# A change to a kernel

A Trainium2 kernel in raw Bass. Each change is traced through the code before it is run; then its result is given, and at the end why.

## The inputs

From the reference program:

~~~python
kernel_name = 'mk_seq_postln_d2_jaxref_r8_2b206b'
~~~

The reference program's inputs, by name, type and shape:

~~~text
L0_attn_x: float32 [32, 256, 128]
L0_attn_Q: float32 [16, 64, 128]
L0_attn_K: float32 [16, 64, 128]
L0_attn_VO: float32 [16, 128, 128]
L0_ffn_router_w: float32 [64, 128]
L0_ffn_w_gate: float32 [64, 128, 96]
L0_ffn_w_up: float32 [64, 128, 96]
L0_ffn_w_down: float32 [64, 96, 128]
L0_ffn_ws_gate_up: float32 [128, 192]
L0_ffn_ws_down: float32 [96, 128]
L1_attn_Wqkv: float32 [384, 128]
L1_attn_Wout: float32 [128, 128]
L1_attn_bout: float32 [128]
L1_ffn_w1_w: float32 [512, 128]
L1_ffn_w1_s: float32 [512]
L1_ffn_w2_w: float32 [512, 128]
L1_ffn_w2_s: float32 [512]
L1_ffn_h1_w: float32 [512, 512]
L1_ffn_h1_s: float32 [512]
L1_ffn_h2_w: float32 [512, 512]
L1_ffn_h2_s: float32 [512]
L1_ffn_w3_w: float32 [128, 512]
L1_ffn_w3_s: float32 [128]
~~~

## The kernel

This version passes the check below. Parts that the changes do not touch are left out, as marked.

~~~python
from contextlib import ExitStack
import numpy as np
import concourse.bass as bass
from concourse import mybir
F32 = mybir.dt.float32
F32R = mybir.dt.float32r
BF16 = mybir.dt.bfloat16
I32 = mybir.dt.int32
ALU = mybir.AluOpType
ACT = mybir.ActivationFunctionType
AX = mybir.AxisListType
P = 128
# ... lines 13 to 20 left out
class Signal:
    def __init__(self, nc, ctx, name, per=1, credit=0):
        self.sem = ctx.enter_context(nc.semaphore(name))
        self.per = per
        self.credit = credit
    def value(self, b, k=1):
        return b * self.per + (k + self.credit)
def wait(engine, signal, b, k=1):
    v = signal.value(b, k)
    if isinstance(v, int) and v <= 0:
        return
    engine.wait_ge(signal.sem, v)
def wait_alone(engine, signal, b, k, constants):
    engine.wait_ge(constants.sem, 5)
    wait(engine, signal, b, k)
class Order:
    def __init__(self, nc, ctx, engine, name, per):
        self.done = Signal(nc, ctx, name, per)
# ... lines 39 to 46 left out
    def end(self):
        assert self.n == self.done.per, (self.n, self.done.per)
def interleave(attention, mid, ffn, a, b, c, more):
    for pos in range(POSITIONS):
# ... lines 51 to 64 left out
def pipeline(engine, attention, mid, ffn, n):
    interleave(attention, mid, ffn, 1, 0, None, True)
    interleave(attention, mid, ffn, 2, 1, 0, True)
    with engine.Fori(3, n - 1) as i:
        interleave(attention, mid, ffn, i, i - 1, i - 2, True)
    interleave(attention, mid, ffn, n - 1, n - 2, n - 3, False)
    interleave(attention, mid, ffn, None, n - 1, n - 2, False)
    interleave(attention, mid, ffn, None, None, n - 1, False)
def build(nc, A):
# ... lines 74 to 80 stand in the diff
    HP = H // 2
    TC = T // P
    assert (T, D, H, E, FX, TC, HP, KB) == (256, 128, 16, 64, 96, 2, 8, 4)
    GROUPS = E // 4
    PAIRS = E // 2
    with ExitStack() as ctx:
        def sb(name, shape, dt=F32):
            return ctx.enter_context(nc.sbuf_tensor(name, shape, dt))
        def bank(name):
            return ctx.enter_context(nc.psum_tensor(name, [P, 512], F32))
        def sig(name, per=1, credit=0):
            return Signal(nc, ctx, name, per, credit)
# ... lines 93 to 105 left out
        for name, cols in (("w1", DH), ("w2", DH), ("h1", KB * DH), ("h2", KB * DH),
                           ("wsgu", 2 * FX), ("wq", D), ("wkv", 2 * D)):
            w_split[name] = (sb(name + "h", [P, cols], F32R), sb(name + "l", [P, cols], F32R))
        w3 = sb("w3", [P, KB, D])
        wsd = sb("wsd", [FX, D])
        wout = sb("wout", [P, D])
        rw = sb("rw", [P, E])
# ... lines 113 to 123 left out
        before = sb("before", [P, P], BF16)
# ... lines 125 to 129 left out
        FF = sb("FF", [P, 3, KB * T])
        a1, a2, a3 = FF[:, 0, :], FF[:, 1, :], FF[:, 2, :]
        a1h, a1l = sb("a1h", [P, KB * T], F32R)[:], sb("a1l", [P, KB * T], F32R)[:]
# ... lines 133 to 143 left out
        x1T, x2T, x3T = sb("x1T", [P, T]), sb("x2T", [P, T]), sb("x3T", [P, T])
        x1h, x1l = sb("x1h", [P, T], F32R), sb("x1l", [P, T], F32R)
# ... lines 146 to 148 left out
        rest = sb("rest", [P, TC, E])
        mask = sb("mask", [P, TC, E], BF16)
        negmax = sb("negmax", [P, TC])
        ew = sb("ew", [P, TC, E])
        wm = sb("wm", [P, TC, E])
        wsum = sb("wsum", [P, TC])
        wrec = sb("wrec", [P, TC])
        place = sb("place", [P, TC, E])
        coef = sb("coef", [P, TC, E])
        taken = sb("taken", [P, E])
        live = sb("live", [P, E])
        livemax = sb("livemax", [P, 1])
        flag = sb("flag", [P, 1], I32)
        sth = sb("sth", [FX, T])
        st = sb("st", [FX, T])
        hs = sb("hs", [FX, T])
        kparts = sb("kparts", [P, 4, TC, D])
        kmin, kmax, ke, kf = (kparts[:, i, :, :] for i in range(4))
        qmin, qmax, qe, qf = (sb(n, [P, T]) for n in ("qmin", "qmax", "qe", "qf"))
        vt = sb("vt", [P, TC, D + 1])
        G1 = D // HEAD_DIM1
        kvz = sb("kvz", [P, D + G1])
        den = sb("den", [P, TC, G1])
        dinv = sb("dinv", [P, TC, G1])
# ... lines 173 to 184 stand in the diff
        O = [bank("O0"), bank("O1")]
        M = bank("M")
        F = bank("F")
        x_ld, xT_ld = sig("x_ld", 16), sig("xT_ld", 16)
        xh_sb, xl_sb = sig("xh_sb"), sig("xl_sb")
        y_ps, yh_sb, yl_sb = sig("y_ps", HP), sig("yh_sb", HP), sig("yl_sb", HP)
        g_ps, negm_sb = sig("g_ps", 2 * HP), sig("negm_sb", 2 * HP)
        s_ps, ex_sb = sig("s_ps", 2 * HP), sig("ex_sb", 2 * HP)
        v_ps, v_sb = sig("v_ps", 8), sig("v_sb", 8)
        av_ps, comb = sig("av_ps", H), sig("comb", H)
        stats_sb, var_sb, veps_sb, rstd_sb = (
            [sig(f"{name}{n}") for n in range(4)] for name in ("stats_sb", "var_sb", "veps_sb", "rstd_sb"))
        x1_sb, x1T_ps, x1T_sb, x1h_sb, x1l_sb = (sig(n) for n in ("x1_sb", "x1T_ps", "x1T_sb", "x1h_sb", "x1l_sb"))
        logits_ps, mask_sb, ew_sb = sig("logits_ps"), sig("mask_sb"), sig("ew_sb")
        sgu_ps, sth_sb, hs_sb, sd_ps = sig("sgu_ps"), sig("sth_sb"), sig("hs_sb"), sig("sd_ps")
        cum_ps, coef_sb = sig("cum_ps"), sig("coef_sb")
        x2_sb, x2T_ps, x2h_sb, x2l_sb, x2b_sb = (sig(n) for n in ("x2_sb", "x2T_ps", "x2h_sb", "x2l_sb", "x2b_sb"))
        moe_read = sig("moe_read")
        kv_ps, q_ps, kvm_sb, qm_sb, kve_sb, qe_sb, kf_sb, qf_sb = (
            sig(n) for n in ("kv_ps", "q_ps", "kvm_sb", "qm_sb", "kve_sb", "qe_sb", "kf_sb", "qf_sb"))
        kvp_ps, kvz_sb, nd_ps, o1_sb, oT_ps, oT_sb, wo_ps = (
            sig(n) for n in ("kvp_ps", "kvz_sb", "nd_ps", "o1_sb", "oT_ps", "oT_sb", "wo_ps"))
        wo_read = sig("wo_read")
        x3_sb, x3T_ps, x3h_sb, x3l_sb = (sig(n) for n in ("x3_sb", "x3T_ps", "x3h_sb", "x3l_sb"))
        w12_ps, fth_sb, a1_sb, a1h_sb, a1l_sb = (sig(n, KB) for n in ("w12_ps", "fth_sb", "a1_sb", "a1h_sb", "a1l_sb"))
# ... lines 210 to 220 stand in the diff
        small_ld, qk_ld = sig("small_ld"), sig("qk_ld")
        vo_ld = [sig(f"vo_ld{i}") for i in range(4)]
        split_ld = [sig(f"split_ld{i}") for i in range(4)]
        vo_split = sig("vo_split")
        a_ps, ah_sb, al_sb = sig("a_ps"), sig("ah_sb"), sig("al_sb")
        split_hi, split_lo = sig("split_hi"), sig("split_lo")
# ... lines 227 to 231 left out
        PIECES = [(name, c, min(PIECE, w_split[name][0].shape[1] - c))
                  for name in ("wsgu", "wkv", "wq", "w1", "w2", "h1", "h2")
                  for c in range(0, w_split[name][0].shape[1], PIECE)]
# ... lines 235 to 239 left out
        inexact_sb, low_ps, low_sb, inexact_sum_sb = (sig(n) for n in ("inexact_sb", "low_ps", "low_sb", "inexact_sum_sb"))
        block = ctx.enter_context(nc.Block())
        @block.sync
        def _(sp):
            sp.dma_start(q_in, A["q"]).then_inc(qk_ld.sem, 16)
            sp.dma_start(k_in, A["k"]).then_inc(qk_ld.sem, 16)
            sp.dma_start(xT_in[:], A["xT"][0]).then_inc(xT_ld.sem, 16)
            sp.dma_start(x_res[:], A["x"][0].rearrange("(c p) d -> p c d", p=P)).then_inc(x_ld.sem, 16)
            for i in range(4):
                sp.dma_start(stage_in[:, i, :], A["vo"][:, i * PIECE:(i + 1) * PIECE]).then_inc(vo_ld[i].sem, 16)
            for name, tile in SMALL:
                sp.dma_start(tile, A[name]).then_inc(small_ld.sem, 16)
            for name, tile in ROWS:
                sp.dma_start(tile[:], A[name].partition_broadcast(P)).then_inc(small_ld.sem, 16)
            for n, (name, c, w) in enumerate(PIECES):
                if n < 4:
                    sp.wait_ge(vo_split.sem, n + 1)
                else:
                    sp.wait_ge(split_lo.sem, n - 3)
                sp.dma_start(stage_in[:, n % 4, 0:w], A[name][:, c:c + w]).then_inc(split_ld[n % 4].sem, 16)
            def experts_in(b):
                wait_alone(sp, coef_sb, b, 1, const_sb)
                on = sp.value_load(flag[0:1, 0:1], min_val=0, max_val=1)
# ... lines 263 to 276 stand in the diff
                    return ap[b]
                return ap[bass.ds(b, 1)].rearrange("a p d -> (a p) d")
            def step(a, b, c, more):
                if a is not None and more:
                    wait(sp, xl_sb, a)
                    sp.dma_start(xT_in[:], rows(A["xT"], a + 1)).then_inc(xT_ld.sem, 16)
                if b is not None:
                    experts_in(b)
                if a is not None and more:
                    wait(sp, comb, a, 1)
                    sp.dma_start(x_res[:], rows(A["x"], a + 1).rearrange("(c p) d -> p c d", p=P)).then_inc(x_ld.sem, 16)
                if c is not None:
                    wait(sp, yout_sb, c)
                    sp.dma_start(rows(A["out"], c).rearrange("(c p) d -> p c d", p=P), yout[:]).then_inc(out_st.sem, 16)
# ... lines 291 to 293 left out
            with sp.Fori(3, NB - 1) as i:
# ... lines 295 to 298 left out
            wait(sp, out_st, NB - 1, 16)
        @block.gpsimd
        def _(pool):
# ... lines 302 to 308 left out
            for tile, src in ((ident, ones), (ident_bf, ones_bf)):
                nc.gpsimd.affine_select(out=tile[:], in_=src[:], compare_op=ALU.is_equal, fill=0.0, base=0,
                                        pattern=[[-1, P]], channel_multiplier=1).then_inc(const_sb.sem, 1)
            nc.gpsimd.affine_select(out=before[:], in_=ones_bf[:], compare_op=ALU.is_gt, fill=0.0, base=0,
                                    pattern=[[1, P]], channel_multiplier=-1).then_inc(const_sb.sem, 1)
            grid = headmask[:].rearrange("p (g e) -> p g e", e=HEAD_DIM1)
            steps = [[-HEAD_DIM1, P // HEAD_DIM1], [0, HEAD_DIM1]]
            nc.gpsimd.affine_select(out=grid, in_=ones[:].rearrange("p (g e) -> p g e", e=HEAD_DIM1),
                                    compare_op=ALU.is_ge, fill=0.0, base=0, pattern=steps,
                                    channel_multiplier=1).then_inc(const_sb.sem, 1)
            pool.wait_ge(const_sb.sem, 4)
            nc.gpsimd.affine_select(out=grid, in_=grid, compare_op=ALU.is_ge, fill=0.0, base=HEAD_DIM1 - 1,
                                    pattern=[[HEAD_DIM1, P // HEAD_DIM1], [0, HEAD_DIM1]],
                                    channel_multiplier=-1).then_inc(const_sb.sem, 1)
# ... lines 323 to 326 left out
                                        ALU.subtract).then_inc(split_lo.sem, 1)
            def inverse_std(b, n):
                wait(pool, var_sb[n], b)
                nc.gpsimd.tensor_tensor(veps[:, n, :], mv[:, n, :, 1], ln_eps[:], ALU.add).then_inc(veps_sb[n].sem, 1)
                wait(pool, veps_sb[n], b)
                nc.gpsimd.tensor_tensor(rstd[:, n, :], veps[:, n, :], minus_half[:], ALU.pow)\
# ... lines 333 to 338 stand in the diff
                elif pos == 3:
                    wait(pool, ew_sb, b)
                    wait(pool, mask_sb, b)
                    nc.gpsimd.tensor_tensor(wm[:], ew[:], mask[:], ALU.mult).then_inc(wm_sb.sem, 1)
                elif pos == 2:
# ... lines 344 to 349 stand in the diff
                    low(x2l[:], x2T[:], x2h[:], x2l_sb)
                    for c in range(TC):
                        ins = nc.gpsimd.tensor_tensor(x2b[:, c, :], x2[:, c, :], bout[:], ALU.add)
                    ins.then_inc(x2b_sb.sem, 1)
                elif pos == 11:
                    wait(pool, kve_sb, b)
# ... lines 356 to 361 left out
            def ffn(c, pos):
                if pos == 1:
                    wait(pool, x3h_sb, c)
                    low(x3l[:], x3T[:], x3h[:], x3l_sb)
                elif 2 <= pos < 2 + KB:
                    t = slice((pos - 2) * T, (pos - 1) * T)
                    wait(pool, a1h_sb, c, pos - 1)
                    low(a1l[:, t], a1[:, t], a1h[:, t], a1l_sb)
                elif pos in (6, 7):
                    t = slice((pos - 6) * 512, (pos - 5) * 512)
                    wait(pool, a2h_sb, c, pos - 5)
                    low(a2l[:, t], a2[:, t], a2h[:, t], a2l_sb)
                elif pos == 13:
                    wait(pool, w3_read, c)
                    nc.gpsimd.tensor_tensor(res_ffn[:], res_ffn[:], x3[:], ALU.add).then_inc(res_ffn_sb.sem, 1)
                elif pos == 14:
# ... lines 378 to 383 stand in the diff
        @block.tensor
        def _(pe):
            mm = nc.tensor.matmul
            def three(out, wh, wl, mh, ml):
                mm(out, wh, mh, start=True, stop=False)
                mm(out, wh, ml, start=False, stop=False)
                return mm(out, wl, mh, start=False, stop=True)
            pe.sem_inc(rT_ps.sem, rT_ps.credit)
            pe.sem_inc(rd_ps.sem, rd_ps.credit)
            pe.wait_ge(qk_ld.sem, 32)
            for n in range(4):
                if n >= 2:
                    pe.wait_ge(al_sb.sem, n - 1)
                for j in range(4):
                    h = 4 * n + j
                    ins = mm(S[n % 2][:, j * D:(j + 1) * D], q_in[:, h * D:(h + 1) * D], k_in[:, h * D:(h + 1) * D],
                             start=True, stop=True)
                ins.then_inc(a_ps.sem, 1)
            def y(a, p):
                wait(pe, yl_sb, a, p)
                for j in range(2):
                    w = slice((2 * p + j) * D, (2 * p + j + 1) * D)
                    ins = three(Y[:, j * T:(j + 1) * T], Ah[:, w], Al[:, w], xh[:], xl[:])
                ins.then_inc(y_ps.sem, 1)
            def guard(a, p, tc):
                wait(pe, yh_sb, a, p + 1)
                wait(pe, negm_sb, a, 2 * p + tc)
                for j in range(2):
                    c = j * T + tc * P
                    ins = mm(G[:, j * T:(j + 1) * T], yh[:, p % 2, c:c + P], xh[:], start=True, stop=True)
                ins.then_inc(g_ps.sem, 1)
            def scores(a, p, uc):
# ... lines 416 to 422 left out
                u = slice(uc * P, (uc + 1) * P)
                mm(S[uc][:], xh[:, u], yh[:, p % 2, :], start=True, stop=False)
                mm(S[uc][:], xh[:, u], yl[:, p % 2, :], start=False, stop=False)
                mm(S[uc][:], xl[:, u], yh[:, p % 2, :], start=False, stop=False)
            def minus_max(a, p, uc):
                if uc == 0:
                    wait(pe, negm_sb, a, 2 * p + 2)
                for j in range(2):
                    for tc in range(TC):
                        c = j * T + tc * P
                        ins = mm(S[uc][:, c:c + P], negm[:, p % 2, tc, j:j + 1].to_broadcast([P, P]), ident_bf[:],
                                 start=False, stop=(j == 1 and tc == TC - 1))
                ins.then_inc(s_ps.sem, 1)
            def v_piece(a, n):
# ... lines 437 to 443 left out
                u = slice(uc * P, (uc + 1) * P)
                w = slice(nb * 512, (nb + 1) * 512)
                three((S + O)[n % 4][:], xh[:, u], xl[:, u], VOh[:, w], VOl[:, w]).then_inc(v_ps.sem, 1)
            def weigh(a, p):
# ... lines 448 to 450 left out
                for j in range(2):
# ... lines 452 to 454 left out
                    for tc in range(TC):
                        c = j * T + tc * P
                        for uc in range(TC):
                            ins = mm(O[j][:, tc * T:tc * T + D + 1], Ex[:, p % 2, uc, c:c + P], V[:, uc, h, :],
# ... lines 459 to 493 left out
                    ins = nc.tensor.transpose(out[:, c * P:(c + 1) * P], src[:, c, :], ident[:])
                return ins
            def experts(b):
                on = pe.value_load(flag[0:1, 0:1], min_val=0, max_val=1)
                with pe.If(on > 0):
                    if isinstance(b, int) and b == NB - 1:
# ... lines 500 to 554 stand in the diff
                    wait(pe, wo_read, b, 0)
                    turn(M, x1).then_inc(x1T_ps.sem, 1)
                elif pos == 1:
                    wait(pe, x1h_sb, b)
                    for c in range(TC):
                        ins = mm(M[:, c * E:(c + 1) * E], x1T[:, c * P:(c + 1) * P], rw[:], start=True, stop=True)
                    ins.then_inc(logits_ps.sem, 1)
                elif pos == 3:
# ... lines 563 to 565 left out
                    for n in range(2):
                        w = slice(n * FX, (n + 1) * FX)
                        ins = three(M[0:FX, n * T:(n + 1) * T], wh[:, w], wl[:, w], x1h[:], x1l[:])
                    ins.then_inc(sgu_ps.sem, 1)
                elif pos == 5:
                    wait(pe, hs_sb, b)
                    m0, m1 = mask[:, 0, :], mask[:, 1, :]
                    mm(M[:, 0:E], before[:], m0, start=True, stop=True)
                    mm(M[:, E:2 * E], before[:], m1, start=True, stop=False)
                    mm(M[:, E:2 * E], ones_bf[:], m0, start=False, stop=True)
                    mm(M[:, 2 * E:3 * E], ones_bf[:], m0, start=True, stop=False)
                    mm(M[:, 2 * E:3 * E], ones_bf[:], m1, start=False, stop=True).then_inc(cum_ps.sem, 1)
                elif pos == 6:
                    wait(pe, coef_sb, b)
                    for c in range(TC):
                        ins = mm(M[:, c * P:(c + 1) * P], hs[:, c * P:(c + 1) * P], wsd[:], start=(c == 0),
                                 stop=False, skip_group_check=True)
                    ins.then_inc(sd_ps.sem, 1)
                elif pos == 7:
                    wait_alone(pe, coef_sb, b, 1, const_sb)
                    experts(b)
                elif pos == 9:
                    wait(pe, x2_sb, b)
                    turn(M, x2).then_inc(x2T_ps.sem, 1)
                elif pos == 10:
                    wait(pe, x2l_sb, b)
                    wh, wl = w_split["wkv"]
                    for c in range(TC):
                        t = slice(c * P, (c + 1) * P)
                        ins = three(M[:, c * 2 * D:(c + 1) * 2 * D], x2h[:, t], x2l[:, t], wh[:], wl[:])
                    ins.then_inc(kv_ps.sem, 1)
                elif pos == 11:
                    wait(pe, kvm_sb, b)
                    wh, wl = w_split["wq"]
                    three(M[:, 0:T], wh[:], wl[:], x2h[:], x2l[:]).then_inc(q_ps.sem, 1)
                elif pos == 12:
                    wait(pe, kf_sb, b)
                    wait(pe, qm_sb, b)
                    for c in range(TC):
                        ins = mm(M[:, 0:D + 1], kf[:, c, :], vt[:, c, :], start=(c == 0), stop=(c == TC - 1))
                    ins.then_inc(kvp_ps.sem, 1)
                elif pos == 13:
                    wait(pe, kvz_sb, b)
                    wait(pe, qf_sb, b)
                    for c in range(TC):
                        ins = mm(M[:, c * 2 * D:c * 2 * D + D + G1], qf[:, c * P:(c + 1) * P], kvz[:], start=True,
                                 stop=True)
                    ins.then_inc(nd_ps.sem, 1)
                elif pos == 14:
                    wait(pe, o1_sb, b)
                    turn(M, o1).then_inc(oT_ps.sem, 1)
                elif pos == 15:
                    wait(pe, oT_sb, b)
                    for c in range(TC):
                        ins = mm(M[:, c * D:(c + 1) * D], oT[:, c * P:(c + 1) * P], wout[:], start=True, stop=True)
                    ins.then_inc(wo_ps.sem, 1)
            def ffn_products(c, pos, low):
# ... lines 623 to 626 left out
                elif 1 <= pos < 1 + KB:
# ... lines 628 to 632 left out
                    for out, name in ((F[:, 0:T], "w1"), (F[:, T:2 * T], "w2")):
                        wh, wl = w_split[name]
                        w = slice(j * P, (j + 1) * P)
                        if low:
                            ins = three(out, wh[:, w], wl[:, w], x3h[:], x3l[:])
                        else:
                            mm(out, wh[:, w], x3h[:], start=True, stop=False)
                            ins = mm(out, wh[:, w], x3l[:], start=False, stop=True)
                    ins.then_inc(w12_ps.sem, 1)
                elif pos in (5, 6, 8, 9):
# ... lines 643 to 654 left out
                    for j in range(2):
                        for kb in range(KB):
                            w = slice(kb * DH + (2 * n + j) * P, kb * DH + (2 * n + j + 1) * P)
                            t = slice(kb * T, (kb + 1) * T)
# ... lines 659 to 661 left out
                            mm(o, wh[:, w], mh[:, t], start=(kb == 0), stop=False)
                            if low:
                                mm(o, wl[:, w], mh[:, t], start=False, stop=False)
                            ins = mm(o, wh[:, w], ml[:, t], start=False, stop=(kb == KB - 1))
                    ins.then_inc(done.sem, 1)
                elif pos == 12:
                    wait(pe, a3_sb, c, 2)
                    for t in range(TC):
                        for kb in range(KB):
                            ins = mm(F[:, t * D:(t + 1) * D], a3[:, kb * T + t * P:kb * T + (t + 1) * P], w3[:, kb, :],
# ... lines 672 to 675 left out
            pe.wait_ge(const_sb.sem, 5)
# ... lines 677 to 680 left out
            for n in range(FFN_PIECES):
                ins = mm(M[:], ones_bf[:], inexact[:, n * PIECE:(n + 1) * PIECE], start=(n == 0),
# ... lines 683 to 685 left out
            low_on = pe.value_load(low_flag[0:1, 0:1], min_val=0, max_val=1)
            with pe.If(low_on > 0):
                pipeline(pe, attention, mid, lambda c, pos: ffn_products(c, pos, True), NB)
            with pe.Else():
                pipeline(pe, attention, mid, lambda c, pos: ffn_products(c, pos, False), NB)
        @block.scalar
        def _(act):
            act_do = nc.scalar.activation
            act.sem_inc(rhT_sb.sem, rhT_sb.credit)
            for n in range(4):
                act.wait_ge(a_ps.sem, n + 1)
                act_do(Ah[:, n * 512:(n + 1) * 512], S[n % 2][:], ACT.Copy).then_inc(ah_sb.sem, 1)
            act.wait_ge(xT_ld.sem, 16)
            act_do(xh[:], xT_in[:], ACT.Copy).then_inc(xh_sb.sem, 1)
            def y_high(a, p):
                wait(act, y_ps, a, p + 1)
                wait(act, s_ps, a, 2 * p - 2)
                act_do(yh[:, p % 2, :], Y[:], ACT.Copy).then_inc(yh_sb.sem, 1)
            def v_copy(a, n):
# ... lines 705 to 708 left out
                act_do(V[:, uc, 4 * nb:4 * nb + 4, 0:D], (S + O)[n % 4][:].rearrange("p (h d) -> p h d", d=D), ACT.Copy)\
                    .then_inc(v_sb.sem, 1)
            LATE = 4
            def exponentials(a, p):
                for uc in range(TC):
                    wait(act, s_ps, a, 2 * p + uc + 1)
                    wait(act, av_ps, a, 2 * p - 2)
                    act_do(Ex[:, p % 2, uc, :], S[uc][:], ACT.Exp, scale=SCALE).then_inc(ex_sb.sem, 1)
            def attention(part, a, p, more, between):
# ... lines 718 to 729 left out
                elif part == "values":
# ... lines 731 to 738 left out
                    if p == HP - 1 and more:
                        wait(act, xT_ld, a + 1, 16)
                        wait(act, s_ps, a, 2 * HP)
                        act_do(xh[:], xT_in[:], ACT.Copy).then_inc(xh_sb.sem, 1)
                else:
                    between()
# ... lines 745 to 750 stand in the diff
                        for c in range(TC):
                            wait(act, rgu_ps, b, q * 2 + c + 1)
# ... lines 753 to 778 stand in the diff
            def mid(b, pos):
                if pos == 1:
                    wait(act, x1T_ps, b)
                    halves(x1T[:], x1h[:], x1h_sb)
                elif pos == 3:
                    wait(act, mask_sb, b)
                    for c in range(TC):
                        ins = act_do(ew[:, c, :], M[:, c * E:(c + 1) * E], ACT.Exp, bias=negmax[:, c:c + 1])
                    ins.then_inc(ew_sb.sem, 1)
                elif pos == 4:
                    wait(act, sgu_ps, b)
                    act_do(sth[:], M[0:FX, 0:T], ACT.Tanh, scale=0.5).then_inc(sth_sb.sem, 1)
                elif pos == 8:
                    wait_alone(act, coef_sb, b, 1, const_sb)
                    experts(b)
# ... lines 794 to 796 left out
                elif pos == 11:
                    wait(act, kv_ps, b)
                    kv = M[:].rearrange("p (c n) -> p c n", c=TC)
                    act_do(kmin, kv[:, :, 0:D], ACT.Relu, scale=-1.0)
                    act_do(kmax, kv[:, :, 0:D], ACT.Relu)
                    act_do(vt[:, :, 0:D], kv[:, :, D:2 * D], ACT.Copy).then_inc(kvm_sb.sem, 1)
                    wait(act, kvm_sb, b)
                    act_do(ke, kmin, ACT.Exp, scale=-1.0).then_inc(kve_sb.sem, 1)
                elif pos == 12:
                    wait(act, q_ps, b)
                    act_do(qmin[:], M[:, 0:T], ACT.Relu, scale=-1.0)
                    act_do(qmax[:], M[:, 0:T], ACT.Relu).then_inc(qm_sb.sem, 1)
                    wait(act, qm_sb, b)
                    act_do(qe[:], qmin[:], ACT.Exp, scale=-1.0).then_inc(qe_sb.sem, 1)
                elif pos == 15:
                    wait(act, oT_ps, b)
                    act_do(oT[:], M[:, 0:T], ACT.Copy).then_inc(oT_sb.sem, 1)
            def a1_high(c, j):
                t = slice(j * T, (j + 1) * T)
                wait(act, a1_sb, c, j + 1)
                act_do(a1h[:, t], a1[:, t], ACT.Copy).then_inc(a1h_sb.sem, 1)
            def gelu(ps, out, scales, n, done):
                for j in range(2):
                    f = 2 * n + j
                    ins = act_do(out[:, f * T:(f + 1) * T], F[:, j * T:(j + 1) * T], ACT.Gelu, scale=scales[:, f:f + 1])
                ins.then_inc(done.sem, 1)
            def ffn(c, pos):
                if pos == 1:
                    wait(act, x3T_ps, c)
                    act_do(x3T[:], F[:, 0:T], ACT.Copy)
                    act_do(x3h[:], F[:, 0:T], ACT.Copy).then_inc(x3h_sb.sem, 1)
                if 2 <= pos < 2 + KB:
# ... lines 829 to 831 left out
                    act_do(fth[:], F[:, 0:T], ACT.Tanh, scale=s1half[:, j:j + 1]).then_inc(fth_sb.sem, 1)
# ... lines 833 to 836 left out
                if pos in (6, 7):
# ... lines 838 to 841 left out
                    act_do(a2h[:, 512 * n:512 * n + 512], a2[:, 512 * n:512 * n + 512], ACT.Copy).then_inc(a2h_sb.sem, 1)
                if pos in (9, 10):
                    n = pos - 9
                    wait(act, h2_ps, c, n + 1)
                    gelu(h2_ps, a3, sh2, n, a3_sb)
            def high_halves(_, pos):
                if 1 <= pos <= len(PIECES):
# ... lines 849 to 851 left out
                    act_do(w_split[name][0][:, c:c + w], stage_in[:, n % 4, 0:w], ACT.Copy).then_inc(split_hi.sem, 1)
# ... lines 853 to 856 left out
        def _(dve):
# ... lines 858 to 860 left out
            den_order = sig("den_order", H)
            vo_hi = sig("vo_hi")
            for n in range(4):
                w = slice(n * PIECE, (n + 1) * PIECE)
                dve.wait_ge(vo_ld[n].sem, 16)
                v.tensor_copy(VOh[:, w], stage_in[:, n, :]).then_inc(vo_hi.sem, 1)
            for n in range(4):
                w = slice(n * PIECE, (n + 1) * PIECE)
# ... lines 869 to 871 left out
            for n in range(4):
                w = slice(n * 512, (n + 1) * 512)
# ... lines 874 to 878 left out
            dve.sem_inc(rt_sb.sem, rt_sb.credit)
            dve.sem_inc(rh_sb.sem, rh_sb.credit)
# ... lines 881 to 884 left out
            def row_max(a, p, tc):
                wait(dve, g_ps, a, 2 * p + tc + 1)
                wait(dve, s_ps, a, 2 * p - 2)
                v.tensor_reduce(negm[:, p % 2, tc, :], G[:].rearrange("p (j u) -> p j u", j=2), AX.X, ALU.max,
                                negate=True).then_inc(negm_sb.sem, 1)
            def combine(a, h):
                wait(dve, av_ps, a, h + 1)
                o = O[h % 2][:].rearrange("p (c n) -> p c n", c=TC)
# ... lines 893 to 944 left out
            def experts(b):
                on = dve.value_load(flag[0:1, 0:1], min_val=0, max_val=1)
                with dve.If(on > 0):
                    def hidden(it, l):
                        q = it * 4 + l
                        banks = (Y, O[1]) if l % 2 == 0 else S
                        halves = [banks[c][:, 0:4 * FX].rearrange("p (e n) -> p e n", e=2) for c in range(TC)]
                        for c in range(TC):
                            wait(dve, rth_sb, b, q * 2 + c + 1)
                            wait(dve, rh_sb, b, q * 2 + c - 1)
# ... lines 955 to 965 stand in the diff
                            ins.then_inc(rh_sb.sem, 1)
                    with dve.Fori(0, E // 8) as it:
                        wait(dve, rh_sb, b, it * 8)
                        v.tensor_copy(coef8[:], coef[:, :, bass.ds(it * 8, 8)]).then_inc(c8_sb.sem, 1)
                        wait(dve, c8_sb, b, it + 1)
                        for l in range(4):
                            hidden(it, l)
                with dve.Else():
                    dve.sem_inc(rt_sb.sem, E)
                    dve.sem_inc(rh_sb.sem, E)
                    dve.sem_inc(c8_sb.sem, E // 8)
            def mid(b, pos):
# ... lines 978 to 980 left out
                elif pos == 2:
                    wait_alone(dve, logits_ps, b, 1, const_sb)
                    l3 = M[:, 0:TC * E].rearrange("p (c e) -> p c e", c=TC)
# ... lines 984 to 995 left out
                elif pos == 5:
                    wait(dve, sth_sb, b)
                    links.link(v.scalar_tensor_tensor(out=st[:], in0=sth[:], scalar=1.0, in1=M[0:FX, 0:T],
                                                      op0=ALU.add, op1=ALU.mult))
                    v.scalar_tensor_tensor(out=hs[:], in0=st[:], scalar=0.5, in1=M[0:FX, T:2 * T],
                                           op0=ALU.mult, op1=ALU.mult).then_inc(hs_sb.sem, 1)
                elif pos == 6:
                    wait(dve, cum_ps, b)
                    tot = M[:, 2 * E:3 * E]
                    v.scalar_tensor_tensor(out=live[:], in0=taken[:], scalar=CAPACITY, in1=tot, op0=ALU.is_lt,
                                           op1=ALU.mult)
                    for c in range(TC):
                        ins = v.tensor_tensor(place[:, c, :], M[:, c * E:(c + 1) * E], taken[:], ALU.add)
                    links.link(ins)
                    v.tensor_tensor(taken[:], tot, taken[:], ALU.add)
                    v.tensor_reduce(livemax[:], live[:], AX.X, ALU.max)
                    links.link(v.scalar_tensor_tensor(out=place[:], in0=place[:], scalar=CAPACITY, in1=wm[:],
                                                      op0=ALU.is_lt, op1=ALU.mult))
                    wait(dve, rw_ld[1], b, 0)
                    v.tensor_scalar(flag[:], livemax[:], 1.0, None, ALU.min)
# ... lines 1016 to 1027 stand in the diff
                    spread(b, 1, res)
                elif pos == 9:
                    normalize(b, 1, res, x2, x2_sb)
                elif pos == 13:
                    wait(dve, kvp_ps, b)
                    v.tensor_tensor(kvz[:, 0:D], M[:, 0:D], headmask[:], ALU.mult)
                    one_each = headmask[:].rearrange("p (g e) -> p g e", e=HEAD_DIM1)[:, :, 0]
                    v.tensor_scalar(kvz[:, D:D + G1], one_each, M[:, D:D + 1], None, ALU.mult)\
                        .then_inc(kvz_sb.sem, 1)
                elif pos == 14:
                    wait(dve, nd_ps, b)
                    nd = M[:].rearrange("p (c n) -> p c n", c=TC)
# ... lines 1040 to 1046 left out
                elif pos == 16:
                    wait(dve, wo_ps, b)
                    wait(dve, x2b_sb, b)
                    v.tensor_tensor(res[:], M[:, 0:T].rearrange("p (c d) -> p c d", c=TC), x2b[:], ALU.add)\
# ... lines 1051 to 1080 left out
            def scales_ready():
                dve.wait_ge(const_sb.sem, 5)
# ... lines 1083 to 1096 left out
            def low_halves():
                dve.wait_ge(low_ps.sem, 1)
                v.tensor_reduce(inexact_sum[:], M[:], AX.X, ALU.add).then_inc(inexact_sum_sb.sem, 1)
# ... lines 1100 to 1105 left out
def kernel(**inputs):
# ... lines 1107 to 1110 left out
    nb, t, d = x.shape
    heads, rank, _ = g["L0_attn_Q"].shape
    experts, _, fx = g["L0_ffn_w_gate"].shape
    kb = g["L1_ffn_h1_w"].shape[0] // 128
    def blocks(w):
        wt = w.T
        return wt.reshape(-1, 128, wt.shape[1]).transpose(1, 0, 2)
    def by_feature(s):
        return s.reshape(-1, 128).T
    wqkv = g["L1_attn_Wqkv"]
    gate_up = np.concatenate([g["L0_ffn_w_gate"], g["L0_ffn_w_up"]], axis=2)
    arrays = {
        "x": x,
        "xT": x.transpose(0, 2, 1),
        "q": g["L0_attn_Q"].transpose(1, 0, 2).reshape(rank, heads * d),
        "k": g["L0_attn_K"].transpose(1, 0, 2).reshape(rank, heads * d),
# ... lines 1127 to 1134 stand in the diff
        "wkv": wqkv[d:3 * d].T,
        "wout": g["L1_attn_Wout"].T,
        "bout": g["L1_attn_bout"],
        "w1": g["L1_ffn_w1_w"].T,
        "w2": g["L1_ffn_w2_w"].T,
        "h1": blocks(g["L1_ffn_h1_w"]).reshape(128, -1),
        "h2": blocks(g["L1_ffn_h2_w"]).reshape(128, -1),
# ... lines 1142 to 1150 left out
    aps = {k: nc.dram_tensor("in_" + k, a.shape, mybir.dt.from_np(a.dtype), kind="ExternalInput").ap()
           for k, a in arrays.items()}
    aps["out"] = nc.dram_tensor("out", x.shape, F32, kind="ExternalOutput").ap()
# ... lines 1154 to 1156 left out
~~~

## The check

Each version is built for the chip and then run in the instruction-level simulator with its race detector on. The run must end, and the outputs must be finite and agree with the reference within bounds. A version can fail by a data race, a semaphore race, a deadlock, NaN or inf, wrong values, a read of memory that it has not written, or a refusal by the build. The simulator fills memory that was never written with NaN and refuses most reads of bytes that still belong to an earlier tile.

## Change 1, to the kernel above

~~~diff
--- before.py
+++ after.py
@@ -74,7 +74,8 @@
     NB, T, D = A["x"].shape
     H = A["vo"].shape[1] // D
     E = A["wgu"].shape[0] * 4
-    FX = A["wd"].shape[1]
+    KX = A["wd"].shape[2] // D
+    FX = KX * P // 4
     R = A["q"].shape[0]
     DH = A["w1"].shape[1]
     KB = DH // P
@@ -173,12 +174,13 @@
         o1 = sb("o1", [P, TC, D])
         oT = sb("oT", [P, T])
         wgu_in = sb("wgu_in", [P, 2, 4 * 2 * FX])
-        wd_in = sb("wd_in", [FX, 2, 4 * D])
+        wd_in = sb("wd_in", [P, 2, KX * D])
         PAIR = TC * 2 * FX
         rth = a1[:, 0:PAIR].rearrange("p (c e n) -> p c e n", c=TC, e=2)
         rt = a1[:, PAIR:2 * PAIR].rearrange("p (c e n) -> p c e n", c=TC, e=2)
-        rh = a3[:, 0:2 * PAIR].rearrange("p (s c e n) -> p s c e n", s=2, c=TC, e=2)
-        rhT = kparts[0:FX, :, :, :].rearrange("p (s a) c d -> p s (a c d)", s=2)
+        rh = a3[:, 0:2 * PAIR].rearrange("p (c e n) -> p c e n", c=TC, e=4)
+        rhT = kparts[:].rearrange("p a c d -> p (a c d)")
+        wguh, wgul = (a[:, 0:2 * 4 * FX].rearrange("p (s n) -> p s n", s=2) for a in (a1h, a1l))
         coef8 = sb("coef8", [P, TC, 8])
         Y, G = bank("Y"), bank("G")
         S = [bank("S0"), bank("S1")]
@@ -210,11 +212,13 @@
         h1_ps, a2_sb, a2h_sb, a2l_sb = (sig(n, 2) for n in ("h1_ps", "a2_sb", "a2h_sb", "a2l_sb"))
         h2_ps, a3_sb = sig("h2_ps", 2), sig("a3_sb", 2)
         w3_ps, w3_read, yout_sb, out_st = sig("w3_ps"), sig("w3_read"), sig("yout_sb"), sig("out_st", 16)
-        rw_ld = [sig(f"rw_ld{i}", 16 * GROUPS) for i in range(2)]
+        rw_ld = [sig(f"rw_ld{i}", 8 * GROUPS) for i in range(2)]
+        rwd_ld = [sig(f"rwd_ld{i}", 8 * GROUPS) for i in range(2)]
         rgu_ps, rth_sb, rt_sb = sig("rgu_ps", E), sig("rth_sb", E), sig("rt_sb", E, 2)
         rh_sb = sig("rh_sb", E, 4)
-        rT_ps, rhT_sb = sig("rT_ps", PAIRS, 2), sig("rhT_sb", PAIRS, 2)
-        rd_ps = sig("rd_ps", PAIRS, 4)
+        rT_ps, rhT_sb = sig("rT_ps", TC * GROUPS, 2), sig("rhT_sb", TC * GROUPS, 2)
+        rd_ps = sig("rd_ps", GROUPS, 4)
+        rhi_sb, rlo_sb = sig("rhi_sb", PAIRS), sig("rlo_sb", PAIRS, 2)
         c8_sb = sig("c8_sb", 8)
         wm_sb, res_ffn_sb = sig("wm_sb"), sig("res_ffn_sb")
         const_sb, half_sb, ones_sb = sig("const_sb"), sig("half_sb"), sig("ones_sb")
@@ -263,14 +267,15 @@
                 with sp.If(on > 0):
                     with sp.Fori(0, GROUPS // 2) as it:
                         for half in range(2):
-                            wait(sp, rd_ps, b, it * 4 + 2 * half - 2)
                             g = it * 2 + half
+                            wait(sp, rlo_sb, b, it * 4 + 2 * half - 2)
                             sp.dma_start(wgu_in[:, half, :], A["wgu"][bass.ds(g, 1)].rearrange("a p n -> (a p) n"))\
                                 .then_inc(rw_ld[half].sem, 16)
+                            wait(sp, rd_ps, b, it * 2 + half - 1)
                             sp.dma_start(wd_in[:, half, :], A["wd"][bass.ds(g, 1)].rearrange("a p n -> (a p) n"))\
-                                .then_inc(rw_ld[half].sem, 16)
+                                .then_inc(rwd_ld[half].sem, 16)
                 with sp.Else():
-                    for slot in rw_ld:
+                    for slot in rw_ld + rwd_ld:
                         sp.sem_inc(slot.sem, slot.per)
             def rows(ap, b):
                 if isinstance(b, int):
@@ -333,6 +338,16 @@
                     .then_inc(rstd_sb[n].sem, 1)
             def low(out, full, hi, done):
                 nc.gpsimd.tensor_tensor(out, full, hi.bitcast(F32), ALU.subtract).then_inc(done.sem, 1)
+            def experts(b):
+                on = pool.value_load(flag[0:1, 0:1], min_val=0, max_val=1)
+                with pool.If(on > 0):
+                    with pool.Fori(0, E // 8) as it:
+                        for l in range(4):
+                            wait(pool, rhi_sb, b, it * 4 + l + 1)
+                            w = slice((l % 2) * 4 * FX, (l % 2 + 1) * 4 * FX)
+                            low(wgul[:, l % 2, :], wgu_in[:, l // 2, w], wguh[:, l % 2, :], rlo_sb)
+                with pool.Else():
+                    pool.sem_inc(rlo_sb.sem, PAIRS)
             def mid(b, pos):
                 if pos == 0:
                     inverse_std(b, 0)
@@ -344,6 +359,8 @@
                     wait(pool, x1h_sb, b)
                     low(x1l[:], x1T[:], x1h[:], x1l_sb)
                 elif pos == 8:
+                    wait_alone(pool, coef_sb, b, 1, const_sb)
+                    experts(b)
                     inverse_std(b, 1)
                 elif pos == 10:
                     wait(pool, x2h_sb, b)
@@ -378,6 +395,7 @@
                     inverse_std(c, 3)
             def attention(part, a, p, more, between):
                 between()
+            pool.sem_inc(rlo_sb.sem, rlo_sb.credit)
             pool.wait_ge(small_ld.sem, 16 * (len(SMALL) + len(ROWS)))
             fill(attention)
             pipeline(pool, attention, mid, ffn, NB)
@@ -500,55 +518,60 @@
                         wait(pe, comb, b, H)
                     else:
                         wait(pe, yl_sb, b + 1, 5)
+                        wait(pe, negm_sb, b + 1, 9)
                         wait(pe, ex_sb, b + 1, 8)
                         wait(pe, comb, b + 1, 4)
                     def gate_up(it, l):
                         q = it * 4 + l
-                        grp = l // 2
-                        wait(pe, rw_ld[grp], b, it * 32 + 32)
+                        wait(pe, rlo_sb, b, q + 1)
                         banks = (Y, O[1]) if l % 2 == 0 else S
                         for c in range(TC):
                             wait(pe, rh_sb, b, q * 2 + c - 3)
-                            w = wgu_in[:, grp, (l % 2) * 4 * FX:(l % 2 + 1) * 4 * FX]
-                            mm(banks[c][:, 0:4 * FX], x1T[:, c * P:(c + 1) * P], w, start=True, stop=True)\
+                            t = slice(c * P, (c + 1) * P)
+                            three(banks[c][:, 0:4 * FX], x1h[:, t], x1l[:, t], wguh[:, l % 2, :], wgul[:, l % 2, :])\
                                 .then_inc(rgu_ps.sem, 1)
-                    def turn_down(it, l):
-                        q = it * 4 + l
-                        wait(pe, rh_sb, b, q * 2 + 2)
-                        wait(pe, rhT_sb, b, q)
+                    def turn_hidden(it, half):
+                        g = it * 2 + half
                         for c in range(TC):
-                            for e in range(2):
-                                n = c * 2 + e
-                                ins = nc.tensor.transpose(O[0][0:FX, n * P:(n + 1) * P], rh[:, l % 2, c, e, :],
+                            wait(pe, rh_sb, b, g * 4 + c + 3)
+                            wait(pe, rhT_sb, b, g * 2 + c - 1)
+                            for k in range(KX):
+                                ins = nc.tensor.transpose((O[0], G)[c][:, k * P:(k + 1) * P],
+                                                          rh[:, c, :, :].rearrange("p e n -> p (e n)")[:, k * P:(k + 1) * P],
                                                           ident[:])
-                        ins.then_inc(rT_ps.sem, 1)
-                    def down(it, l):
-                        q = it * 4 + l
-                        wait(pe, rhT_sb, b, q + 1)
+                            ins.then_inc(rT_ps.sem, 1)
+                    def down(it, half):
+                        g = it * 2 + half
                         for c in range(TC):
-                            for e in range(2):
-                                n = c * 2 + e
-                                k = (l % 2) * 2 + e
-                                ins = mm(M[:, c * P:(c + 1) * P], rhT[:, l % 2, n * P:(n + 1) * P],
-                                         wd_in[:, l // 2, k * D:(k + 1) * D], start=False, stop=False,
+                            wait(pe, rhT_sb, b, g * 2 + c + 1)
+                            if c == 0:
+                                wait(pe, rwd_ld[half], b, it * 16 + 16)
+                            for k in range(KX):
+                                ins = mm(M[:, c * P:(c + 1) * P], rhT[:, (c * KX + k) * P:(c * KX + k + 1) * P],
+                                         wd_in[:, half, k * D:(k + 1) * D], start=False, stop=False,
                                          skip_group_check=True)
                         ins.then_inc(rd_ps.sem, 1)
-                    def pairs(it, last):
-                        for l in range(4):
-                            if l < 3:
-                                gate_up(it, l + 1)
-                            elif not last:
-                                gate_up(it + 1, 0)
-                            turn_down(it, l)
-                            down(it, l)
+                    def groups(it, first, last):
+                        gate_up(it, 1)
+                        if not first:
+                            down(it - 1, 1)
+                        gate_up(it, 2)
+                        turn_hidden(it, 0)
+                        gate_up(it, 3)
+                        down(it, 0)
+                        if not last:
+                            gate_up(it + 1, 0)
+                        turn_hidden(it, 1)
                     gate_up(0, 0)
-                    with pe.Fori(0, 7) as it:
-                        pairs(it, False)
-                    pairs(7, True)
+                    groups(0, True, False)
+                    with pe.Fori(1, 7) as it:
+                        groups(it, False, False)
+                    groups(7, False, True)
+                    down(7, 1)
                 with pe.Else():
                     pe.sem_inc(rgu_ps.sem, E)
-                    pe.sem_inc(rT_ps.sem, PAIRS)
-                    pe.sem_inc(rd_ps.sem, PAIRS)
+                    pe.sem_inc(rT_ps.sem, rT_ps.per)
+                    pe.sem_inc(rd_ps.sem, rd_ps.per)
             def mid(b, pos):
                 if pos == 0:
                     wait(pe, x1_sb, b)
@@ -745,6 +768,10 @@
             def experts(b):
                 on = act.value_load(flag[0:1, 0:1], min_val=0, max_val=1)
                 with act.If(on > 0):
+                    def high(it, l):
+                        wait(act, rw_ld[l // 2], b, it * 16 + 16)
+                        w = slice((l % 2) * 4 * FX, (l % 2 + 1) * 4 * FX)
+                        act_do(wguh[:, l % 2, :], wgu_in[:, l // 2, w], ACT.Copy).then_inc(rhi_sb.sem, 1)
                     def tanh(it, l):
                         q = it * 4 + l
                         banks = (Y, O[1]) if l % 2 == 0 else S
@@ -753,26 +780,35 @@
                             wait(act, rt_sb, b, q * 2 + c - 1)
                             gate = banks[c][:, 0:4 * FX].rearrange("p (e n) -> p e n", e=2)[:, :, 0:FX]
                             act_do(rth[:, c, :, :], gate, ACT.Tanh, scale=0.5).then_inc(rth_sb.sem, 1)
-                    def hidden(it, l):
-                        q = it * 4 + l
-                        wait(act, rT_ps, b, q + 1)
-                        wait(act, rd_ps, b, q - 1)
-                        act_do(rhT[:, l % 2, :], O[0][0:FX, :], ACT.Copy).then_inc(rhT_sb.sem, 1)
-                    tanh(0, 0)
-                    with act.Fori(0, 7) as it:
+                    def hidden(it, half):
+                        g = it * 2 + half
+                        wait(act, rd_ps, b, g)
+                        for c in range(TC):
+                            wait(act, rT_ps, b, g * 2 + c + 1)
+                            act_do(rhT[:, c * KX * P:(c + 1) * KX * P], (O[0], G)[c][:, 0:KX * P], ACT.Copy)\
+                                .then_inc(rhT_sb.sem, 1)
+                    def pairs(it, first, last):
                         for l in range(4):
-                            if l < 3:
-                                tanh(it, l + 1)
-                            else:
-                                tanh(it + 1, 0)
-                            hidden(it, l)
-                    for l in range(4):
-                        if l < 3:
-                            tanh(7, l + 1)
-                        hidden(7, l)
+                            tanh(it, l)
+                            if l < 2:
+                                high(it, l + 2)
+                            elif not last:
+                                high(it + 1, l - 2)
+                            if l == 0 and not first:
+                                hidden(it - 1, 1)
+                            elif l == 2:
+                                hidden(it, 0)
+                    high(0, 0)
+                    high(0, 1)
+                    pairs(0, True, False)
+                    with act.Fori(1, 7) as it:
+                        pairs(it, False, False)
+                    pairs(7, False, True)
+                    hidden(7, 1)
                 with act.Else():
                     act.sem_inc(rth_sb.sem, E)
-                    act.sem_inc(rhT_sb.sem, PAIRS)
+                    act.sem_inc(rhT_sb.sem, rhT_sb.per)
+                    act.sem_inc(rhi_sb.sem, PAIRS)
             def halves(full, hi, done):
                 act_do(full, M[:, 0:T], ACT.Copy)
                 act_do(hi, M[:, 0:T], ACT.Copy).then_inc(done.sem, 1)
@@ -955,11 +991,12 @@
                             v.scalar_tensor_tensor(out=rt[:, c, :, :], in0=rth[:, c, :, :], scalar=1.0,
                                                    in1=halves[c][:, :, 0:FX], op0=ALU.add, op1=ALU.mult)\
                                 .then_inc(rt_sb.sem, 1)
-                        wait(dve, rT_ps, b, q - 1)
+                        if l % 2 == 0:
+                            wait(dve, rT_ps, b, q)
                         for c in range(TC):
                             wait(dve, rt_sb, b, q * 2 + c + 1)
                             for e in range(2):
-                                ins = v.scalar_tensor_tensor(out=rh[:, l % 2, c, e, :], in0=rt[:, c, e, :],
+                                ins = v.scalar_tensor_tensor(out=rh[:, c, (l % 2) * 2 + e, :], in0=rt[:, c, e, :],
                                                              scalar=coef8[:, c, 2 * l + e:2 * l + e + 1],
                                                              in1=halves[c][:, e, FX:2 * FX], op0=ALU.mult,
                                                              op1=ALU.mult)
@@ -1016,12 +1053,11 @@
                     for c in range(TC):
                         ins = v.tensor_scalar(coef[:, c, :], place[:, c, :], wrec[:, c:c + 1], 0.5, ALU.mult, ALU.mult)
                     ins.then_inc(coef_sb.sem, 1)
-                elif pos == 7:
+                elif pos == 8:
                     wait_alone(dve, coef_sb, b, 1, const_sb)
                     experts(b)
-                elif pos == 8:
                     wait(dve, sd_ps, b)
-                    wait(dve, rd_ps, b, PAIRS)
+                    wait(dve, rd_ps, b, GROUPS)
                     v.tensor_tensor(res[:], M[:, 0:T].rearrange("p (c d) -> p c d", c=TC), x1[:], ALU.add)\
                         .then_inc(moe_read.sem, 1)
                     wait(dve, moe_read, b)
@@ -1127,8 +1163,8 @@
         "vo": g["L0_attn_VO"].transpose(1, 0, 2).reshape(d, heads * d),
         "rw": g["L0_ffn_router_w"].T,
         "wgu": gate_up.reshape(experts // 4, 4, d, 2 * fx).transpose(0, 2, 1, 3).reshape(experts // 4, d, 8 * fx),
-        "wd": g["L0_ffn_w_down"].reshape(experts // 4, 4, fx, d).transpose(0, 2, 1, 3)
-        .reshape(experts // 4, fx, 4 * d),
+        "wd": g["L0_ffn_w_down"].reshape(experts // 4, fx * 4 // 128, 128, d).transpose(0, 2, 1, 3)
+        .reshape(experts // 4, 128, -1),
         "wsgu": g["L0_ffn_ws_gate_up"],
         "wsd": g["L0_ffn_ws_down"],
         "wq": wqkv[0:d].T,
~~~

### Trace

1. The hunks in order.
- Shapes: `KX = A["wd"].shape[2] // D`, with `FX` derived from it.
- Buffers: `wd_in` is reshaped. `rh` becomes one group in `a3`, `rhT` takes full-partition `kparts`, and `wguh`/`wgul` alias `a1h`/`a1l`.
- Signals: `rw_ld` is halved; `rwd_ld`, `rhi_sb` and `rlo_sb` are new; `rT_ps`, `rhT_sb` and `rd_ps` count per group.
- SP: the two DMAs get separate waits and semaphores.
- Pool: a new `experts` at pos 8 and a credit increment.
- PE: a `negm_sb` wait, three-pass gate/up, `turn_hidden` into `O[0]` and `G`, and a new schedule.
- ACT: `high`, a per-group `hidden`, and a new schedule.
- DVE: a new rh index, a new `rT_ps` wait, and `experts` moved from pos 7 to pos 8.
- Host: `wd` layout.

2. Are the shapes and the host layout consistent? `w_down` (64,96,128) becomes (16,3,128,128), then (16,128,384). Thus KX=3 and FX=3*128/4=96, as the assert wants. Row k*128+p of a group is the flattened (e, n) index, and the transpose slices `rearrange("p e n -> p (e n)")` the same way. DVE writes expert `(l % 2) * 2 + e` with coefficient `2 * l + e`, so the order agrees.
- `rh` is 2*4*96=768 columns of 1024.
- `wguh` is 2*384=768 of 1024.
- `rhT` reaches 6*128=768 of 1024.
- `wd_in` shrinks from 4096 to 3072 bytes per partition.
- A gate/up output is 384 fp32 in one bank, and a transpose group is 384 too. Both are legal under the one-bank limit.

3. Are the new operands legal? `low(wgul..., wgu_in..., wguh...)` is SBUF only, so Pool touches no PSUM. `three(...)` uses F32R on both sides, like the shared-expert product. `x1h` and `x1l` come from pos 1 and its successor, were consumed at pos 3, and are next rewritten by the next block.

4. `wgu_in` reuse: `wait(sp, rlo_sb, b, it * 4 + 2 * half - 2)`, credit 2, supplied by `pool.sem_inc(rlo_sb.sem, rlo_sb.credit)`. At it=1, half=0 it needs 2 completed lows, which are pairs 0 and 1, the slot's readers. At it=1, half=1 it needs 4. At it=0, half=0 of block b it needs b*32-2, so pairs 28 and 29 of the previous block are done. ACT's reads precede through `rhi_sb`.

5. Load counts. Each slot gets 8 DMAs of 16 = 128 = 8*GROUPS, for both semaphore lists. ACT waits it*16+16: 16 first, 128 at it=7. PE waits the same on `rwd_ld`. One DMA per semaphore is in flight, since the next follows consumption. `wd_in` waits `rd_ps` for g-1 groups, so group g-2, the last reader of that half, is complete. DVE's older `wait(dve, rw_ld[1], b, 0)` scales with `per` to b*128.

6. `wguh` has two slots. `high(it, 2)` follows `tanh(it, 0)`, whose `rgu_ps` waits cover both products of pair 4it. Those products waited for `rlo_sb`, so Pool's read of the slot is also done. At l=3, `high(it+1, 1)` follows pair 4it+3. Pool rewrites `wgul` only after `rhi_sb`, hence after the same products.

7. `rh` has one group. DVE at q=2g waits `rT_ps` for 2g transposed halves, which is all earlier groups. PE waits `g * 4 + c + 3`: for g=0, c=0 that is 3, the first increment of pair 1; for c=1 it is 4. For g=15, c=1 it is 64=E. `rhT` is written after `wait(act, rd_ps, b, g)`, so all earlier downs have read it. Bank reuse waits `g * 2 + c - 1`, the copy of group g-1's half c.

8. Can the engines lock up? A middle trip on PE: gate 1, down of the previous odd group, gate 2, turn 0, gate 3, down 0, next gate 0, turn 1.
- Gate 2 needs `high(it,2)`, placed before `hidden(it-1,1)`. That load sits behind `wd` of group 2it, which needs down(2it-2), finished a trip earlier.
- Down of group 2it-1 needs `hidden(it-1,1)`, whose transposes precede gate 1.
- Gate 3 needs `high(it,3)`, after tanh 1; gate 1 is done.
- Down 0 needs `hidden(it,0)`, after tanh 2 and `high(it+1,0)`. The latter's load sits behind `wd` of 2it+1, which needs down(2it-1), already issued before gate 2.
- Next gate 0 needs rh of pair l=2, which needs turn 0: issued.
- Turn 1 needs tanh 3, which follows `hidden(it,0)`.
No cycle appears. The first trip drops the previous group and the last adds `hidden(7, 1)` and `down(7, 1)`, matching.

9. Skipped branch: PE adds 64, 32 and 16; ACT adds 64, 32 and 32; Pool 32; SP 128 on each of four. Each equals `per`.

10. Flag: Pool is a new reader. After its read it issues `inverse_std(b, 1)`, needed by DVE's pos 9, before the next flag write. That orders the overwrite.

11. Aliases outside the loop. `a1h`/`a1l` are read by the h1 products at pos 5 and 6. ACT's GELU from F at pos 6 and 7 precedes pos 8; its exact wait lines are left out, but the F results it uses are the output of those products. Later `a1h` writes follow all gate products. `kparts` is last read by the previous block's products, behind ACT's `oT_ps` wait.

12. M accumulation: pos 6 starts once with c=0 and overwrites c=1 under cleared bits; downs then add. DVE reads after `rd_ps` GROUPS, 16 real groups beyond the credit of 4. The transposes go to other banks, so M's bits stay.

13. Bank G is shared with `guard` and `row_max`. `wait(pe, negm_sb, b + 1, 9)` covers row maxima through pair 4, half 0. A `guard(4,1)` itself waits 9 and could safely rewrite G afterwards, since the last down waits for ACT's copy out of G. Is `guard(4,0)` issued before pos 7, and `guard(4,1)` not? The attention order is left out. The `yl_sb` 5 wait fits a pair 4 just begun, and moving DVE to pos 8 lets it produce that ninth maximum before entering `experts`. For the last block `comb` H covers everything.

14. Could DVE at pos 8 first need attention work that PE issues only after its pos 7? Those lines are left out; ACT already entered at pos 8 with PE at 7. Nothing printed makes a cycle.

15. Weighing: all counts, slots and layouts agree, and precision is kept by three passes. The riskiest access is the transpose into G, closed by `wait(pe, negm_sb, b + 1, 9)`; the residual risk is a hang or bank race from the unseen attention order. The forecast is a pass.

Verdict before the run: it passes the check (chance of passing: 75 in 100).

### Result

The version passed the check.

## Why change 1 passed

A near version deadlocked:

~~~text
DeadlockException: Deadlock detected!
simulate(): machine quiescent with 7 timeline(s) still parked — deadlock:
  Core 0: ACT waits for SP, SP waits for PE, PE waits for ACT.
  The program has branches, so an instruction said to be still to come may never run.
  Core 0: ACT is stuck at I-10412 (Activation, kernel.py:771): rw_ld0 (Sem186) is 32 and must be >= 64. SP I-129 (DMACopy, kernel.py:271) adds 16 on each pass of its loop, and SP is stuck in that loop at I-14461; 14 more instructions would add to it.
[cut]
~~~

From that version to this one:

~~~diff
--- before.py
+++ after.py
@@ -213,10 +213,11 @@
         h2_ps, a3_sb = sig("h2_ps", 2), sig("a3_sb", 2)
         w3_ps, w3_read, yout_sb, out_st = sig("w3_ps"), sig("w3_read"), sig("yout_sb"), sig("out_st", 16)
-        rw_ld = [sig(f"rw_ld{i}", 16 * GROUPS) for i in range(2)]
+        rw_ld = [sig(f"rw_ld{i}", 8 * GROUPS) for i in range(2)]
+        rwd_ld = [sig(f"rwd_ld{i}", 8 * GROUPS) for i in range(2)]
         rgu_ps, rth_sb, rt_sb = sig("rgu_ps", E), sig("rth_sb", E), sig("rt_sb", E, 2)
         rh_sb = sig("rh_sb", E, 4)
         rT_ps, rhT_sb = sig("rT_ps", TC * GROUPS, 2), sig("rhT_sb", TC * GROUPS, 2)
         rd_ps = sig("rd_ps", GROUPS, 4)
-        rhi_sb, rlo_sb = sig("rhi_sb", PAIRS), sig("rlo_sb", PAIRS)
+        rhi_sb, rlo_sb = sig("rhi_sb", PAIRS), sig("rlo_sb", PAIRS, 2)
         c8_sb = sig("c8_sb", 8)
         wm_sb, res_ffn_sb = sig("wm_sb"), sig("res_ffn_sb")
@@ -267,12 +268,13 @@
                     with sp.Fori(0, GROUPS // 2) as it:
                         for half in range(2):
-                            wait(sp, rd_ps, b, it * 2 + half - 1)
                             g = it * 2 + half
+                            wait(sp, rlo_sb, b, it * 4 + 2 * half - 2)
                             sp.dma_start(wgu_in[:, half, :], A["wgu"][bass.ds(g, 1)].rearrange("a p n -> (a p) n"))\
                                 .then_inc(rw_ld[half].sem, 16)
+                            wait(sp, rd_ps, b, it * 2 + half - 1)
                             sp.dma_start(wd_in[:, half, :], A["wd"][bass.ds(g, 1)].rearrange("a p n -> (a p) n"))\
-                                .then_inc(rw_ld[half].sem, 16)
+                                .then_inc(rwd_ld[half].sem, 16)
                 with sp.Else():
-                    for slot in rw_ld:
+                    for slot in rw_ld + rwd_ld:
                         sp.sem_inc(slot.sem, slot.per)
             def rows(ap, b):
@@ -394,4 +396,5 @@
             def attention(part, a, p, more, between):
                 between()
+            pool.sem_inc(rlo_sb.sem, rlo_sb.credit)
             pool.wait_ge(small_ld.sem, 16 * (len(SMALL) + len(ROWS)))
             fill(attention)
@@ -543,5 +546,5 @@
                             wait(pe, rhT_sb, b, g * 2 + c + 1)
                             if c == 0:
-                                wait(pe, rw_ld[half], b, it * 32 + 32)
+                                wait(pe, rwd_ld[half], b, it * 16 + 16)
                             for k in range(KX):
                                 ins = mm(M[:, c * P:(c + 1) * P], rhT[:, (c * KX + k) * P:(c * KX + k + 1) * P],
@@ -767,5 +770,5 @@
                 with act.If(on > 0):
                     def high(it, l):
-                        wait(act, rw_ld[l // 2], b, it * 32 + 32)
+                        wait(act, rw_ld[l // 2], b, it * 16 + 16)
                         w = slice((l % 2) * 4 * FX, (l % 2 + 1) * 4 * FX)
                         act_do(wguh[:, l % 2, :], wgu_in[:, l // 2, w], ACT.Copy).then_inc(rhi_sb.sem, 1)
~~~

The tightest place is ACT's schedule. `pairs` issues `high(it + 1, l - 2)` at l=2 before `hidden(it, 0)`, so the gate/up load of the next trip's first group must not depend on `down(it, 0)`.

`wait(sp, rlo_sb, b, it * 4 + 2 * half - 2)` keeps it so. At it=1, half=0 it asks for two completed lows (plus credit 2), and the load is issued before `wait(sp, rd_ps, b, it * 2 + half - 1)`. The `wd` wait queued ahead of it, at it=0, half=1, asks for 0 downs.

The near version put `wait(sp, rd_ps, b, it * 2 + half - 1)` ahead of both DMAs. At it=1, half=0 that asks for one finished down. That `down(0, 0)` waits for `rhT_sb` from `hidden(0, 0)`, which stands behind `high(1, 0)` on ACT. This is the message's ACT, SP, PE ring: `rw_ld0` is 32 and must reach 64. SP's stuck instruction is likely that wait; the message does not name its semaphore.

The split semaphore matters too. With one count, `it * 32 + 32` would still demand the `wd` load and hence the same down (not run). The rule comes from the code: queue order on ACT and SP plus the wait counts.

On a chip. No chip run of this version is shown, and a pass in the simulator leaves that open.

The trace in hindsight. Step 8 decided it. It followed the `wgu_in` load behind `wd` of 2it+1, recounted the need as down(2it-1), "already issued before gate 2", and found no cycle; the near run shows that ring closing when the need is down(2it). Steps 4 and 5 supply the counts: 2 and 4 lows at it=1, 128 on `rw_ld` at it=7.



Steps 11, 13 and 14 rested partly on left-out lines: the GELU waits, the attention order behind `wait(pe, negm_sb, b + 1, 9)`, and the move of DVE's experts to pos 8. The pass settles those doubts for the simulator only.

To carry over. When a kernel prefetches the next group on an engine that must also finish the current one, follow the prefetch's load through every wait queued ahead of it on the loading engine. Check that none needs work which the prefetching engine issues later, and that a shared load semaphore does not bring that need back.
